# Tidying how the vector engine's gate-mixing helpers (shared expert, shared partial, own experts) chain their link-semaphore waits

A Trainium2 kernel in raw Bass, reviewed for correctness before it was run.

## The reference

~~~python
import numpy as np
import jax
import jax.numpy as jnp
def _softmax(x, axis=-1):
    return jax.nn.softmax(x, axis=axis)
def _gelu(x):
    return jax.nn.gelu(x, approximate=True)
def _silu(x):
    return jax.nn.silu(x)
def _sigmoid(x):
    return jax.nn.sigmoid(x)
def _layernorm(x, axis=-1, eps=1e-5):
    m = jnp.mean(x, axis=axis, keepdims=True)
    v = jnp.var(x, axis=axis, keepdims=True)
    return (x - m) / jnp.sqrt(v + eps)
def _scatter_add(tgt, idx, src, axis=0):
    return tgt.at[idx].add(src)
def _segment_sum(src, seg, n):
    return jax.ops.segment_sum(src, seg, n)
kernel_name = 'mk_dlrm_tower_d1_rec_788a3b'
def setup_inputs(seed: int = 0):
    np.random.seed(seed)
    _w = jnp.asarray
    def _rec_inputs():
        import jax
        import jax.numpy as jnp
        _tk = jax.random.key(seed)
        dense_ctx = jax.random.normal(jax.random.fold_in(_tk, 190), (1024, 16), jnp.float32)
        ids = jnp.stack([jax.random.randint(jax.random.fold_in(_tk, 200 + f), (1024,), 0, v, jnp.int32) for f, v in enumerate([10000, 10000, 10000, 1000, 1000])], axis=1)
        tbl_0 = 0.05 * jax.random.normal(jax.random.fold_in(_tk, 500 + 0), (10000, 1024), jnp.float32)
        tbl_1 = 0.05 * jax.random.normal(jax.random.fold_in(_tk, 500 + 1), (10000, 1024), jnp.float32)
        tbl_2 = 0.05 * jax.random.normal(jax.random.fold_in(_tk, 500 + 2), (10000, 1024), jnp.float32)
        tbl_3 = 0.05 * jax.random.normal(jax.random.fold_in(_tk, 500 + 3), (1000, 1024), jnp.float32)
        tbl_4 = 0.05 * jax.random.normal(jax.random.fold_in(_tk, 500 + 4), (1000, 1024), jnp.float32)
        _rk = jax.random.fold_in(_tk, 7)
        W_top1 = 0.0155946 * jax.random.normal(jax.random.fold_in(_tk, 801), (4112, 512), jnp.float32)
        W_top2 = 0.0441942 * jax.random.normal(jax.random.fold_in(_tk, 802), (512, 256), jnp.float32)
        W_top3 = 0.0625 * jax.random.normal(jax.random.fold_in(_tk, 803), (256, 1), jnp.float32)
        b_top1 = jnp.zeros((512,), jnp.float32)
        b_top2 = jnp.zeros((256,), jnp.float32)
        return dense_ctx, ids, tbl_0, tbl_1, tbl_2, tbl_3, tbl_4, W_top1, b_top1, W_top2, b_top2, W_top3
    dense_ctx, ids, tbl_0, tbl_1, tbl_2, tbl_3, tbl_4, W_top1, b_top1, W_top2, b_top2, W_top3 = _rec_inputs()
    def _L0_rec_setup():
        import jax, jax.numpy as jnp
        import numpy as np
        B, D, H, T, NTE, NSE = (4096, 1024, 1024, 4, 2, 2)
        E = T * NTE + NSE
        K = NTE + NSE
        EXPERT_IN_IDX = np.minimum(np.arange(E) // NTE, T)
        SEL = np.array([[t * NTE + j for j in range(NTE)] + list(range(E - NSE, E)) for t in range(T)])
        def _ple_layer(x, W, b, Gw, Gb, Gsw=None, Gsb=None):
            xe = x[:, EXPERT_IN_IDX, :]
            eo = jax.nn.relu(jnp.einsum('bed,edh->beh', xe, W) + b)
            gates = jax.nn.softmax(jnp.einsum('btd,tdk->btk', x[:, :T, :], Gw) + Gb, axis=-1)
            sel_eo = eo[:, SEL, :]
            task_out = jnp.einsum('btk,btkh->bth', gates, sel_eo)
            if Gsw is None:
                return task_out
            gs = jax.nn.softmax(x[:, T, :] @ Gsw + Gsb, axis=-1)
            shared_out = jnp.einsum('be,beh->bh', gs, eo)
            return jnp.concatenate([task_out, shared_out[:, None, :]], axis=1)
        key = jax.random.key(seed)
        ks = jax.random.split(key, 8)
        s = 0.02
        return {'inputs': jax.random.normal(ks[0], (B, T + 1, D), jnp.float32), 'W0': jax.random.normal(ks[1], (E, D, H), jnp.float32) * s, 'b0': jnp.zeros((E, H), jnp.float32), 'G0w': jax.random.normal(ks[2], (T, D, K), jnp.float32) * s, 'G0b': jnp.zeros((T, K), jnp.float32), 'Gs0w': jax.random.normal(ks[3], (D, E), jnp.float32) * s, 'Gs0b': jnp.zeros((E,), jnp.float32), 'W1': jax.random.normal(ks[4], (E, H, H), jnp.float32) * s, 'b1': jnp.zeros((E, H), jnp.float32), 'G1w': jax.random.normal(ks[5], (T, H, K), jnp.float32) * s, 'G1b': jnp.zeros((T, K), jnp.float32)}
    _L0_rec_all = _L0_rec_setup()
    _L0_rec_in = {k: v for k, v in _L0_rec_all.items() if k in ('W0', 'b0', 'G0w', 'G0b', 'Gs0w', 'Gs0b', 'W1', 'b1', 'G1w', 'G1b', )}
    del _L0_rec_all
    return {
        "dense_ctx": dense_ctx,
        "ids": ids,
        "tbl_0": tbl_0,
        "tbl_1": tbl_1,
        "tbl_2": tbl_2,
        "tbl_3": tbl_3,
        "tbl_4": tbl_4,
        "W_top1": W_top1,
        "b_top1": b_top1,
        "W_top2": W_top2,
        "b_top2": b_top2,
        "W_top3": W_top3,
        "L0_rec_W0": _L0_rec_in["W0"],
        "L0_rec_b0": _L0_rec_in["b0"],
        "L0_rec_G0w": _L0_rec_in["G0w"],
        "L0_rec_G0b": _L0_rec_in["G0b"],
        "L0_rec_Gs0w": _L0_rec_in["Gs0w"],
        "L0_rec_Gs0b": _L0_rec_in["Gs0b"],
        "L0_rec_W1": _L0_rec_in["W1"],
        "L0_rec_b1": _L0_rec_in["b1"],
        "L0_rec_G1w": _L0_rec_in["G1w"],
        "L0_rec_G1b": _L0_rec_in["G1b"],
    }
def reference(dense_ctx, ids, tbl_0, tbl_1, tbl_2, tbl_3, tbl_4, W_top1, b_top1, W_top2, b_top2, W_top3, L0_rec_W0, L0_rec_b0, L0_rec_G0w, L0_rec_G0b, L0_rec_Gs0w, L0_rec_Gs0b, L0_rec_W1, L0_rec_b1, L0_rec_G1w, L0_rec_G1b):
    import jax
    import jax.numpy as jnp
    def _L0_rec_ref(inputs, W0, b0, G0w, G0b, Gs0w, Gs0b, W1, b1, G1w, G1b):
        import jax, jax.numpy as jnp
        import numpy as np
        B, D, H, T, NTE, NSE = (4096, 1024, 1024, 4, 2, 2)
        E = T * NTE + NSE
        K = NTE + NSE
        EXPERT_IN_IDX = np.minimum(np.arange(E) // NTE, T)
        SEL = np.array([[t * NTE + j for j in range(NTE)] + list(range(E - NSE, E)) for t in range(T)])
        def _ple_layer(x, W, b, Gw, Gb, Gsw=None, Gsb=None):
            xe = x[:, EXPERT_IN_IDX, :]
            eo = jax.nn.relu(jnp.einsum('bed,edh->beh', xe, W) + b)
            gates = jax.nn.softmax(jnp.einsum('btd,tdk->btk', x[:, :T, :], Gw) + Gb, axis=-1)
            sel_eo = eo[:, SEL, :]
            task_out = jnp.einsum('btk,btkh->bth', gates, sel_eo)
            if Gsw is None:
                return task_out
            gs = jax.nn.softmax(x[:, T, :] @ Gsw + Gsb, axis=-1)
            shared_out = jnp.einsum('be,beh->bh', gs, eo)
            return jnp.concatenate([task_out, shared_out[:, None, :]], axis=1)
        h = _ple_layer(inputs, W0, b0, G0w, G0b, Gs0w, Gs0b)
        return _ple_layer(h, W1, b1, G1w, G1b)
    e = jnp.stack([tbl_0[ids[:, 0]], tbl_1[ids[:, 1]], tbl_2[ids[:, 2]], tbl_3[ids[:, 3]], tbl_4[ids[:, 4]]], axis=1)
    z = _L0_rec_ref(e, L0_rec_W0, L0_rec_b0, L0_rec_G0w, L0_rec_G0b, L0_rec_Gs0w, L0_rec_Gs0b, L0_rec_W1, L0_rec_b1, L0_rec_G1w, L0_rec_G1b)
    z = z.reshape(z.shape[0], -1)
    h = jnp.concatenate([z, dense_ctx], axis=1)
    h = jnp.maximum(h @ W_top1 + b_top1, 0.0)
    h = jnp.maximum(h @ W_top2 + b_top2, 0.0)
    y = h @ W_top3
    return y
_drawn_inputs = setup_inputs
def setup_inputs(seed=0):
    import zlib
    import numpy as np
    out = dict(_drawn_inputs(seed))
    spreads = {'b_top1': (0.0, 0.1),
     'b_top2': (0.0, 0.1),
     'L0_rec_b0': (0.0, 0.1),
     'L0_rec_G0b': (0.0, 0.8),
     'L0_rec_Gs0b': (0.0, 0.8),
     'L0_rec_b1': (0.0, 0.1),
     'L0_rec_G1b': (0.0, 0.8)}
    factors = {'tbl_0': 8.0,
     'tbl_1': 8.0,
     'tbl_2': 8.0,
     'tbl_3': 8.0,
     'tbl_4': 8.0,
     'L0_rec_W0': 5.092,
     'L0_rec_G0w': 8.0,
     'L0_rec_Gs0w': 8.0,
     'L0_rec_G1w': 8.0}
    for name, (base, spread) in spreads.items():
        noise = np.random.default_rng([zlib.crc32(name.encode()), seed]).standard_normal(out[name].shape)
        drawn = base * np.exp(spread * noise) if base else spread * noise
        out[name] = jnp.asarray(drawn.astype(out[name].dtype))
    for name, factor in factors.items():
        out[name] = (out[name] * factor).astype(out[name].dtype)
    return out
~~~

## The kernel before

This version passed the check below.

Parts that the change does not touch are left out, as marked.

~~~python
from contextlib import ExitStack
import concourse.bass as bass
from concourse import mybir
F32 = mybir.dt.float32
F32R = mybir.dt.float32r
I32 = mybir.dt.int32
ALU = mybir.AluOpType
ACT = mybir.ActivationFunctionType
AX = mybir.AxisListType
P = 128
B = 1024
D = 1024
T = 4
E = 10
KT = D // P
BT = B // P
HALF = 512
K0 = 4
KS = E
F1, F2, DC = 512, 256, 16
PAIRS = KT
UNITS = 2 * PAIRS
PASSES = 2 * T + 1
LAST = UNITS * PASSES
M1 = F1 // P
WM = 2 * P
def dlrm_tower(nc, dense_ctx, ids, tbl, W_top1, b_top1, W_top2, b_top2, W_top3,
               W0, b0, G0w, G0b, Gs0w, Gs0b, W1, b1, G1w, G1b, y):
    with ExitStack() as ctx:
        def sb(name, shape, dt=F32):
            return ctx.enter_context(nc.sbuf_tensor(name, shape, dt))
        def sem(name):
            return ctx.enter_context(nc.semaphore(name))
        eo_dram = nc.dram_tensor("eo_scratch", (2, KT, P, B), F32, kind="Internal").ap()
        part_dram = nc.dram_tensor("part_scratch", (T, KT, P, B), F32, kind="Internal").ap()
        gs_dram = nc.dram_tensor("gs_scratch", (KS, B), F32, kind="Internal").ap()
        g0_dram = nc.dram_tensor("g0_scratch", (T, K0, B), F32, kind="Internal").ap()
        g1_dram = nc.dram_tensor("g1_scratch", (T, K0, B), F32, kind="Internal").ap()
        g0w_dram = nc.dram_tensor("g0w_scratch", (T, K0, D), F32, kind="Internal").ap()
        xh = sb("xh", [P, KT, B], F32R)
        xl = sb("xl", [P, KT, B], F32R)
        A = sb("A", [P, KT, B])
        r_offset = nc.sbuf_base
        R = sb("R", [P, KT, B])
        zh = nc.alloc_sbuf_tensor_at("zh", [P, T, B], F32R, offset=r_offset)
        zl = nc.alloc_sbuf_tensor_at("zl", [P, T, B], F32R, offset=r_offset + T * B * 4)
        G = sb("G", [P, 6, B])
        eo = sb("eo", [P, 4, B])
        sp = sb("sp", [P, 2, B])
        tmp = sb("tmp", [P, B])
        ws = sb("ws", [P, 2, KT * P])
        wh = sb("wh", [P, 2, KT * P], F32R)
# ... lines 53 to 62 left out
        h1 = A[:, 0:M1, :]
        part_tile = [A[:, 6, :], A[:, 7, :], sp[:, 0, :], sp[:, 1, :]]
        g1_tiles = [G[:, 2:4, :], G[:, 4:6, :], A[:, 4:6, :], G[:, 0:2, :]]
        logit_rows = G[:, 0, :]
# ... lines 67 to 70 left out
        gw_first, gw_next = G[:, 0:K0, :], G[:, 2:2 + K0, :]
        bias_rows = eo[:, 0, 0:2 * P]
        g0w_raw, g0w_sorted, g0w_rows = sp[:, 0, 0:P], sp[:, 0, P:2 * P], sp[:, 0, 2 * P:3 * P]
        h2 = sp[:, 0:2, :]
        yrow = G[0:1, 0, :]
        pu = ctx.enter_context(nc.psum_tensor("pu", [P, 2, B], F32))
        pm = ctx.enter_context(nc.psum_tensor("pm", [P, 4, HALF], F32))
        TP_BANK = [2, 3, 0, 1]
# ... lines 79 to 208 left out
        def _(pool):
# ... lines 210 to 231 left out
            def save_eo(j, par):
                for e in range(2):
                    pool.wait_ge(relu_done, 2 * j + e + 1)
                    pool.dma_start(eo_dram[e, j], eo[:, 2 * par + e, :]).then_inc(eo_saved[2 * par + e], 16)
            save_eo(0, 0)
            save_gates(0, KS, gs_dram)
# ... lines 238 to 248 left out
            def load_eo(t, j):
                if not (isinstance(j, int) and t == j == 0):
                    pool.wait_ge(sp_used, PAIRS * t + j)
                for e in range(2):
                    pool.dma_start(sp[:, e, :], eo_dram[e, j]).then_inc(sp_loaded, 16)
            def save_part(t, j, s):
                pool.wait_ge(part_ready, PAIRS * t + j + 1)
                pool.dma_start(part_dram[t, j], sp[:, s, :]).then_inc(part_saved[s], 16)
            for t in range(T):
                load_eo(t, 0)
# ... lines 259 to 298 left out
        def _(act):
# ... lines 300 to 311 left out
            def relu(m, s, slot, step, col):
                act.wait_ge(steps_done, step + 1)
                act.activation(eo[:, slot, :], pu[:, s, :], ACT.Relu, bias=bias[:, col]).then_inc(relu_done, 1)
            def gate_weights(g, raw, K):
                if not (isinstance(g, int) and g == 0):
# ... lines 317 to 533 left out
                        transpose_x(tr_next, 2 * k)
                        transpose_x(tr_next, 2 * k + 1)
                begin(n0)
                if kind == "shared0":
                    for h in range(2):
                        def x_made(k):
                            i = h * KT + k
                            if i + 2 < 2 * KT:
                                transpose_x(0, i + 2)
                            pe.wait_ge(xt_l, i + 1)
                        unit(0, before=x_made, halves=(h,), last=h == 1)
                    for k in range(KT):
                        gate_logits(k)
                    pe.wait_ge(g0w_sort, 1)
                    pe.transpose(pm[:, 0, 0:P], g0w_sorted, ident[:, :]).then_inc(g0w_tr, 1)
                else:
                    unit(0, before=lambda k: pe.wait_ge(*x_ready(k)),
                         after=gates_in_first_unit if kind == "task0" else gate_logits)
                begin(n0 + 1)
                unit(1, after=None if kind == "task0" else gates_in_unit)
                with pe.Fori(1, PAIRS - 1) as j:
                    for e in range(2):
                        begin(n0 + 2 * j + e)
                        unit(e)
                begin(n0 + UNITS - 2)
                unit(0)
                begin(n0 + UNITS - 1)
                unit(1, after=x_read)
            pe.wait_ge(s_ident, 1)
            pe.wait_ge(s_rows, 16 * 5)
            for c, n in ((0, 80), (1, 88)):
                pe.transpose(pu[:, 1, c * HALF:c * HALF + n], bias_rows[0:n, c * P:(c + 1) * P],
                             ident[0:n, 0:n]).then_inc(s_btr, 1)
            transpose_x(0, 0)
            transpose_x(0, 1)
            pe.wait_ge(s_bias, 2)
            one_pass("shared0", 0, 0, 0, KS, None, 2 * KT, 1)
            def task(t, nxt):
                r = t + 1
                one_pass("task0", 2 * t + 1, None, t, K0, lambda k: (xt_l, 2 * KT * r + 2 * k + 2), 2 * KT * r + 14,
                         None)
                one_pass("task1", 2 * t + 2, t + 1, t, K0, lambda k: (xs_l, KT * t + k + 1), 2 * KT * (r + 1), nxt)
            with pe.Fori(0, T - 1) as t:
                task(t, t + 2)
            task(T - 1, None)
            def top_step(j, c, m, first=False):
                rows = DC if first else P
                last = isinstance(j, int) and j == PAIRS
                z = (xh, xl) if last else (zh, zl)
                w = [wide(x, c, WM) for x in (wh, wl)]
                for t in range(1 if first else T):
                    if c == 0 and m == 0:
                        if first:
                            pe.wait_ge(dense_l, 1)
                        else:
                            pe.wait_ge(z_l, T * (j - 1) + t + 1)
                    mm = product(pu[:, m, :], [x[0:rows, t, m * P:(m + 1) * P] for x in w],
                                 (z[0][0:rows, t, :], z[1][0:rows, t, :]), t == 0, first or t == T - 1)
                mm.then_inc(steps_done, 1)
            def top(j, first=False):
                for c in range(2):
                    pe.wait_ge(w_l, LAST + 4 * j + 2 + c + 1)
                    for m in range(2):
                        if c == 0:
                            pe.wait_ge(relu_done, LAST + 2 * j + m + 1)
                        else:
                            pe.wait_ge(top_added, 4 * j + m + 1)
                        top_step(j, c, m, first)
            pe.wait_ge(s_dense, 16)
            for b in range(BT):
                tr = pe.transpose(pm[0:DC, b // 4, (b % 4) * P:(b % 4 + 1) * P], dense[:, b, :], ident[:, :])
            tr.then_inc(dense_tr, 1)
            for e in range(2):
                begin(LAST + e)
                unit(e, before=(lambda k: pe.wait_ge(xs_l, KT * T + k + 1)) if e == 0 else None)
            top(0, first=True)
            with pe.Fori(1, PAIRS) as j:
                for e in range(2):
                    pe.wait_ge(w_l, LAST + 4 * j + e + 1)
                    pe.wait_ge(top_added, 4 * (j - 1) + 3 + e)
                    unit(e)
                top(j)
            for c in range(2):
                pe.wait_ge(w_l, LAST + 4 * PAIRS + c + 1)
                for m in range(2):
                    pe.wait_ge(top_added, 4 * (PAIRS - 1) + 3 + 2 * c + m)
                    top_step(PAIRS, c, m)
            pe.wait_ge(w_l, LAST + 4 * PAIRS + 3)
            w = [wide(x, 0, WM) for x in (wh, wl)]
            for m in range(2):
                pe.wait_ge(top_added, 4 * PAIRS + 3 + m)
                for k in range(M1):
                    if m == 0:
                        pe.wait_ge(h1_l, k + 1)
                    mm = product(pu[:, m, :], [x[:, k, m * P:(m + 1) * P] for x in w],
                                 (zh[:, k, :], zl[:, k, :]), k == 0, k == M1 - 1)
                mm.then_inc(steps_done, 1)
            for k in range(2):
                pe.wait_ge(h2_done, k + 1)
                for h in range(2):
                    mm = pe.matmul(pm[0:1, h, :], bias[:, 166 + k:167 + k], h2[:, k, h * HALF:(h + 1) * HALF],
                                   start=k == 0, stop=k == 1)
            mm.then_inc(y_done, 1)
        @block.vector
        def _(dve):
            def low(out, src, high, done):
                dve.tensor_tensor(out, src, high.bitcast(F32), ALU.subtract).then_inc(done, 1)
            def w_low(n, s, k=slice(0, P), cols=slice(0, KT * P)):
                dve.wait_ge(w_h, n + 1)
                low(wl[k, s, cols], ws[k, s, cols], wh[k, s, cols], w_l)
            def gate_weights(g, raw, K):
                dve.wait_ge(gp_h, g + 1)
                low(gp[:, :, K:2 * K], raw.rearrange("p (k c) -> p k c", c=K), gp[:, :, 0:K], gp_l)
            def x_transposed(r, i):
                dve.wait_ge(xt_h, 2 * KT * r + i + 1)
                k, h = half_tile(r, i)
                cols = slice(h * HALF, (h + 1) * HALF)
                low(xl[:, k, cols], pm[:, TP_BANK[i % 4], :], xh[:, k, cols], xt_l)
            def x_tile(src, r, k):
                dve.wait_ge(xs_h, KT * r + k + 1)
                low(xl[:, k, :], src[:, k, :], xh[:, k, :], xs_l)
            class Links:
                def __init__(self, s, base):
                    self.s, self.n = s, base
                def add(self, ins):
                    ins.then_inc(self.s, 1)
                    self.n = self.n + 1
                    return self.n
                def wait(self, n):
                    dve.wait_ge(self.s, n)
            def softmax(kind, p, g, t, K, b_gates):
                N = K * BT
                L = Links(soft_link, soft_steps(kind, t)[0])
                v = lambda a: a[:, 0:N].rearrange("p (k b) -> p k b", b=BT)
                bias_b = b_gates.unsqueeze(2).to_broadcast([P, K, BT])
                if not (isinstance(p, int) and p == 0):
                    dve.wait_ge(eo_used, PAIRS * p)
                if kind == "task0":
                    dve.wait_ge(logit_link, K0 * BT * (t + 1))
                    L.wait(L.add(dve.tensor_tensor(v(logit), v(logit0), bias_b, ALU.add)))
                else:
                    by_b = pm[:, 2, 0:2 * N].rearrange("p (b k) -> p k b", b=BT)
                    dve.wait_ge(g1_done, g + 1)
                    L.wait(L.add(dve.tensor_copy(v(low_part), by_b[:, K:2 * K, :])))
                    L.wait(L.add(dve.tensor_tensor(v(logit), by_b[:, 0:K, :], v(low_part), ALU.add)))
                    L.wait(L.add(dve.tensor_tensor(v(logit), v(logit), bias_b, ALU.add)))
                L.wait(L.add(dve.tensor_reduce(top, v(logit).rearrange("p k b -> p b k"), AX.X, ALU.max)))
                L.wait(L.add(dve.tensor_tensor(v(logit), v(logit), top.unsqueeze(1).to_broadcast([P, K, BT]),
                                               ALU.subtract)))
                dve.wait_ge(exp_done, p + 1)
                L.wait(L.add(dve.tensor_reduce(total, v(expo).rearrange("p k b -> p b k"), AX.X, ALU.add)))
                L.wait(L.add(dve.reciprocal(inverse, total)))
                L.add(dve.tensor_tensor(v(prob), v(expo), inverse.unsqueeze(1).to_broadcast([P, K, BT]), ALU.mult))
            LOGIT_TILES = [(), (), (0,), (1,), (2, 3), (4, 5), (6, 7), ()]
            def next_logits(r, weights, tmp_free, j, tiles):
                if tiles:
                    dve.wait_ge(tmp_free[0], tmp_free[1] + j)
                for b in tiles:
                    dve.wait_ge(gathered[b], 16 * (r + 2))
                    if b == 0:
                        dve.wait_ge(gw_loaded, 16 * (r + 1))
                    for c in range(K0):
                        n = K0 * BT * r + K0 * b + c
                        if b or c:
                            dve.wait_ge(logit_link, n)
                        dve.tensor_tensor_reduce(tmp[:, :], R[:, b, :], weights[:, c, :], 1.0, 0.0, ALU.mult, ALU.add,
                                                 logit0[:, c * BT + b:c * BT + b + 1]).then_inc(logit_link, 1)
            def one_pass(kind, p, g, t, K, b_gates, body, after, logits=None):
                n0 = UNITS * p
                w_low(n0 + 1, 1)
                if kind == "task0":
                    softmax(kind, p, g, t, K, b_gates)
                    w_low(n0 + 2, 0)
                else:
                    w_low(n0 + 2, 0)
                    softmax(kind, p, g, t, K, b_gates)
                if kind == "shared0":
                    dve.wait_ge(g0w_tr, 1)
                    dve.tensor_copy(g0w_rows, pm[:, 0, 0:P]).then_inc(g0w_row, 1)
                def pair(j, par):
                    w_low(n0 + 2 * j + 1, 1)
                    body(j - 1, 1 - par, lambda: w_low(n0 + 2 * j + 2, 0))
                if logits is None:
                    pairs(dve, pair)
                else:
                    for j in range(1, PAIRS):
                        pair(j, j % 2)
                        logits(j, LOGIT_TILES[j])
                after()
            def wait_logits(r, j):
                done = sum(len(LOGIT_TILES[i]) for i in range(j + 1))
                if done:
                    dve.wait_ge(logit_link, K0 * (BT * r + done))
            def shared0(j, par, weights=lambda: None):
                L = Links(s0_link, 2 * j)
                if j:
                    dve.wait_ge(eo_used, j)
                wait_logits(0, j)
                dve.wait_ge(gs_loaded, 16)
                dve.wait_ge(relu_done, 2 * j + 2)
                a = L.add(dve.tensor_tensor(A[:, j, :], eo[:, 2 * par, :], G[:, 4, :], ALU.mult))
                b = L.add(dve.tensor_tensor(tmp[:, :], eo[:, 2 * par + 1, :], G[:, 5, :], ALU.mult))
                L.wait(b)
                dve.tensor_tensor(A[:, j, :], A[:, j, :], tmp[:, :], ALU.add).then_inc(eo_used, 1)
                weights()
            def from_shared(t, j):
                L = Links(sp_link, 2 * (PAIRS * t + j))
                dve.wait_ge(gk_loaded, 16 * (t + 1))
                dve.wait_ge(sp_loaded, 32 * (PAIRS * t + j + 1))
                L.add(dve.tensor_tensor(R[:, j, :], sp[:, 0, :], G[:, 2, :], ALU.mult))
                b = L.add(dve.tensor_tensor(sp[:, 1, :], sp[:, 1, :], G[:, 3, :], ALU.mult))
                L.wait(b)
                dve.tensor_tensor(R[:, j, :], R[:, j, :], sp[:, 1, :], ALU.add).then_inc(sp_used, 1)
            def own_first(t, j, par, L):
                dve.wait_ge(relu_done, UNITS * (2 * t + 1) + 2 * j + 1)
                dve.wait_ge(g_loaded, 16 * (2 * t + 1))
                dve.wait_ge(gs_loaded, 16 * (t + 2))
                dve.wait_ge(eo_used, PAIRS * (2 * t + 1) + j)
                a = L.add(dve.tensor_tensor(tmp[:, :], eo[:, 2 * par, :], G[:, 0, :], ALU.mult))
                L.wait(a)
                L.add(dve.tensor_tensor(eo[:, 2 * par, :], eo[:, 2 * par, :], G[:, 4, :], ALU.mult))
                dve.wait_ge(sp_used, PAIRS * t + j + 1)
                L.add(dve.tensor_tensor(R[:, j, :], R[:, j, :], tmp[:, :], ALU.add))
            def own_second(t, j, par, L):
                dve.wait_ge(relu_done, UNITS * (2 * t + 1) + 2 * j + 2)
                L.wait(L.n)
                a = L.add(dve.tensor_tensor(tmp[:, :], eo[:, 2 * par + 1, :], G[:, 1, :], ALU.mult))
                L.wait(a)
                dve.tensor_tensor(R[:, j, :], R[:, j, :], tmp[:, :], ALU.add).then_inc(h_ready, 1)
                L.add(dve.tensor_tensor(eo[:, 2 * par + 1, :], eo[:, 2 * par + 1, :], G[:, 5, :], ALU.mult))
            def to_shared(t, j, par, L):
                L.add(dve.tensor_tensor(A[:, j, :], A[:, j, :], eo[:, 2 * par, :], ALU.add))
                L.wait(L.n)
                dve.tensor_tensor(A[:, j, :], A[:, j, :], eo[:, 2 * par + 1, :], ALU.add).then_inc(eo_used, 1)
            def task0(t):
                def body(j, par, weights):
                    L = Links(gate_link, 6 * (PAIRS * t + j))
                    if isinstance(j, int) and j == 0:
                        from_shared(t, j)
                    own_first(t, j, par, L)
                    own_second(t, j, par, L)
                    if isinstance(j, int) and j == 0:
                        weights()
                    to_shared(t, j, par, L)
                    if not (isinstance(j, int) and j == 0):
                        weights()
                    from_shared(t, j + 1)
                return body
            def task0_end(t):
                j, par = PAIRS - 1, 1
                def go():
                    L = Links(gate_link, 6 * (PAIRS * t + j))
                    gate_weights(t + 1, raw(graw1, t), K0)
                    for k in range(4):
                        x_tile(R, t, k)
                    own_first(t, j, par, L)
                    for k in range(4, KT - 1):
                        x_tile(R, t, k)
                    own_second(t, j, par, L)
                    x_tile(R, t, KT - 1)
                    to_shared(t, j, par, L)
                return go
            def task1(t, logits):
                def body(j, par, weights=lambda: None):
                    dve.wait_ge(g_loaded, 16 * (2 * t + 2))
                    dve.wait_ge(relu_done, UNITS * (2 * t + 2) + 2 * j + 2)
                    if logits:
                        wait_logits(t + 1, j)
                    dve.wait_ge(eo_used, PAIRS * (2 * t + 2) + j)
                    if not (isinstance(j, int) and j == 0):
                        dve.wait_ge(part_ready, PAIRS * t + j)
                    if not (isinstance(j, int) and j < 2):
                        dve.wait_ge(part_saved[par], 16 * (PAIRS // 2) * t + 8 * (j - par))
                    dve.tensor_tensor(sp[:, par, :], eo[:, 2 * par, :], G[:, 0, :], ALU.mult)
                    dve.tensor_tensor(tmp[:, :], eo[:, 2 * par + 1, :], G[:, 1, :], ALU.mult).then_inc(eo_used, 1)
                    dve.wait_ge(eo_used, PAIRS * (2 * t + 2) + j + 1)
                    dve.tensor_tensor(sp[:, par, :], sp[:, par, :], tmp[:, :], ALU.add).then_inc(part_ready, 1)
                    weights()
                return body
            def raw(g, t):
                return g[:, bass.ds(t * (KT * K0), KT * K0)]
            for c, n in ((0, 80), (1, 88)):
                dve.wait_ge(s_btr, c + 1)
                dve.tensor_copy(bias[:, c * 80:c * 80 + n], pu[:, 1, c * HALF:c * HALF + n]).then_inc(s_bias, 1)
            w_low(0, 0)
            for i in range(2 * KT):
                x_transposed(0, i)
            dve.wait_ge(s_graw, 16)
            gate_weights(0, graws[:, :], KS)
            dve.wait_ge(s_g0w, 16)
            dve.tensor_copy(g0w_sorted.rearrange("p (t c k) -> p t c k", t=T, c=K0),
                            g0w_raw.rearrange("p (t k c) -> p t c k", t=T, c=K0)).then_inc(g0w_sort, 1)
            dve.wait_ge(s_gb, 16 * 3)
            def shared0_end():
                for i in range(2 * KT):
                    x_transposed(1, i)
                shared0(PAIRS - 1, 1)
            one_pass("shared0", 0, 0, 0, KS, gb[:, 2 * T * K0:2 * T * K0 + KS], shared0, shared0_end,
                     lambda j, tiles: next_logits(0, gw_first, (eo_used, 0), j, tiles))
            def task(t, last):
                one_pass("task0", 2 * t + 1, None, t, K0, gb[:, bass.ds(t * K0, K0)], task0(t), task0_end(t))
                body = task1(t, not last)
                def task1_end():
                    if last:
                        for k in range(KT):
                            x_tile(A, T, k)
                    else:
                        for i in range(2 * KT):
                            x_transposed(t + 2, i)
                    body(PAIRS - 1, 1)
                one_pass("task1", 2 * t + 2, t + 1, t, K0, gb[:, bass.ds((T + t) * K0, K0)], body, task1_end,
                         None if last else
                         lambda j, tiles: next_logits(t + 1, gw_next, (part_ready, PAIRS * t), j, tiles))
            with dve.Fori(0, T - 1) as t:
                task(t, False)
            task(T - 1, True)
            w_low(LAST + 1, 1)
            def z_first(j, par, t):
                L = Links(z_link, 2 * (T * j + t))
                if t:
                    L.wait(L.n)
                elif isinstance(j, int) and j == 0:
                    dve.wait_ge(part_ready, PAIRS * T)
                else:
                    dve.wait_ge(z_raw, T * j)
                dve.wait_ge(relu_done, LAST + 2 * j + 1)
                dve.wait_ge(part_loaded[t], 16 * (j + 1))
                dve.wait_ge(g1_loaded[t], 16)
                L.wait(L.add(dve.tensor_tensor(tmp[:, :], eo[:, 2 * par, :], g1_tiles[t][:, 0, :], ALU.mult)))
                L.add(dve.tensor_tensor(part_tile[t], part_tile[t], tmp[:, :], ALU.add))
            def z_second(j, par, t):
                dve.wait_ge(relu_done, LAST + 2 * j + 2)
                if t:
                    dve.wait_ge(z_raw, T * j + t)
                else:
                    dve.wait_ge(z_link, 2 * T * (j + 1))
                dve.tensor_tensor(tmp[:, :], eo[:, 2 * par + 1, :], g1_tiles[t][:, 1, :], ALU.mult).then_inc(z_used, 1)
                dve.wait_ge(z_used, T * j + t + 1)
                dve.tensor_tensor(part_tile[t], part_tile[t], tmp[:, :], ALU.add).then_inc(z_raw, 1)
            def add_top(j, m):
                dve.wait_ge(steps_done, LAST + 6 * j + 2 + m + 1)
                if isinstance(j, int) and j == 0:
                    dve.wait_ge(xs_l, KT * (T + 1))
                    dve.tensor_copy(h1[:, m, :], pu[:, m % 2, :]).then_inc(top_added, 1)
                else:
                    dve.wait_ge(top_added, 4 * j + m - 3)
                    dve.tensor_tensor(h1[:, m, :], pu[:, m % 2, :], h1[:, m, :], ALU.add).then_inc(top_added, 1)
            def split_z(j):
                last = isinstance(j, int) and j == PAIRS - 1
                zh_, zl_ = (xh, xl) if last else (zh, zl)
                for t in range(T):
                    dve.wait_ge(z_h, T * j + t + 1)
                    low(zl_[:, t, :], part_tile[t], zh_[:, t, :], z_l)
            rows = dict(k=slice(0, DC), cols=slice(0, WM))
            dve.wait_ge(dense_h, 1)
            low(zl[0:DC, 0, :].rearrange("p (h c) -> p h c", h=2), pm[0:DC, 0:2, :],
                zh[0:DC, 0, :].rearrange("p (h c) -> p h c", h=2), dense_l)
            w_low(LAST + 2, 0, **rows)
            for t in range(T):
                z_first(0, 0, t)
            w_low(LAST + 3, 1, **rows)
            for c in range(2):
                add_top(0, 2 * c)
                add_top(0, 2 * c + 1)
                z_second(0, 0, c)
                w_low(LAST + 4 + c, c)
            z_second(0, 0, 2)
            z_second(0, 0, 3)
            split_z(0)
            def last_pair(j, par):
                n = LAST + 4 * j
                last = isinstance(j, int) and j == PAIRS - 1
                w_low(n + 2, 0)
                for t in range(T):
                    z_first(j, par, t)
                w_low(n + 3, 1)
                z_second(j, par, 0)
                z_second(j, par, 1)
                add_top(j, 0)
                z_second(j, par, 2)
                add_top(j, 1)
                w_low(n + 4, 0)
                z_second(j, par, 3)
                if last:
                    split_z(j)
                add_top(j, 2)
                add_top(j, 3)
                w_low(n + 5, 1)
                if not last:
                    split_z(j)
            pairs(dve, last_pair)
            for m in range(M1):
                dve.wait_ge(steps_done, LAST + 6 * PAIRS + m + 1)
                dve.wait_ge(top_added, 4 * (PAIRS - 1) + m + 1)
                dve.tensor_tensor(h1[:, m, :], pu[:, m % 2, :], h1[:, m, :], ALU.add).then_inc(top_added, 1)
                if m == 1:
                    w_low(LAST + 4 * PAIRS + 2, 0)
                dve.wait_ge(top_added, 4 * PAIRS + m + 1)
                dve.tensor_scalar(eo[:, m, :], h1[:, m, :], bias[:, 160 + m:161 + m], 0.0, ALU.add,
                                  ALU.max).then_inc(h1_relu, 1)
                dve.wait_ge(h1_relu, m + 1)
                dve.wait_ge(h1_h, m + 1)
                low(zl[:, m, :], eo[:, m, :], zh[:, m, :], h1_l)
_TABLES = ['tbl_0', 'tbl_1', 'tbl_2', 'tbl_3', 'tbl_4']
_FIRST = ['dense_ctx', 'ids']
_REST = ['W_top1', 'b_top1', 'W_top2', 'b_top2', 'W_top3', 'L0_rec_W0', 'L0_rec_b0', 'L0_rec_G0w', 'L0_rec_G0b',
         'L0_rec_Gs0w', 'L0_rec_Gs0b', 'L0_rec_W1', 'L0_rec_b1', 'L0_rec_G1w', 'L0_rec_G1b']
def kernel(**inputs):
    import numpy as _np
    import concourse.bacc as _bacc
    from concourse import mybir as _mybir
    from concourse.bass_utils import run_bass_kernel_spmd as _run
    nc = _bacc.Bacc("TRN2", target_bir_lowering=False, num_devices=1)
    arrays, args = {}, {}
    for name in _FIRST + _TABLES + _REST:
        a = _np.ascontiguousarray(inputs[name])
        arrays[f"in_{name}"] = a
        args[name] = nc.dram_tensor(f"in_{name}", a.shape, _mybir.dt.from_np(a.dtype), kind="ExternalInput").ap()
    y = nc.dram_tensor("y", (1024, 1), _mybir.dt.float32, kind="ExternalOutput").ap()
    dlrm_tower(nc, *[args[n] for n in _FIRST], [args[n] for n in _TABLES], *[args[n] for n in _REST], y)
    r = _run(nc, [arrays], core_ids=[0])
    return r.results[0]["y"]
~~~

## The change

The vector-engine helpers that mix expert outputs with their gates order their dependent steps through a small `Links` counter on a semaphore. The edit folds each pair "keep the returned count, then wait on it" into one nested `L.wait(L.add(...))`, the form that `softmax` and `z_first` already use. It also drops a name in `shared0` that nothing read. The instruction stream and every semaphore value are meant to stay as they were.

~~~diff
--- before.py
+++ after.py
@@ -730,36 +730,32 @@
                     dve.wait_ge(eo_used, j)
                 wait_logits(0, j)
                 dve.wait_ge(gs_loaded, 16)
                 dve.wait_ge(relu_done, 2 * j + 2)
-                a = L.add(dve.tensor_tensor(A[:, j, :], eo[:, 2 * par, :], G[:, 4, :], ALU.mult))
-                b = L.add(dve.tensor_tensor(tmp[:, :], eo[:, 2 * par + 1, :], G[:, 5, :], ALU.mult))
-                L.wait(b)
+                L.add(dve.tensor_tensor(A[:, j, :], eo[:, 2 * par, :], G[:, 4, :], ALU.mult))
+                L.wait(L.add(dve.tensor_tensor(tmp[:, :], eo[:, 2 * par + 1, :], G[:, 5, :], ALU.mult)))
                 dve.tensor_tensor(A[:, j, :], A[:, j, :], tmp[:, :], ALU.add).then_inc(eo_used, 1)
                 weights()
             def from_shared(t, j):
                 L = Links(sp_link, 2 * (PAIRS * t + j))
                 dve.wait_ge(gk_loaded, 16 * (t + 1))
                 dve.wait_ge(sp_loaded, 32 * (PAIRS * t + j + 1))
                 L.add(dve.tensor_tensor(R[:, j, :], sp[:, 0, :], G[:, 2, :], ALU.mult))
-                b = L.add(dve.tensor_tensor(sp[:, 1, :], sp[:, 1, :], G[:, 3, :], ALU.mult))
-                L.wait(b)
+                L.wait(L.add(dve.tensor_tensor(sp[:, 1, :], sp[:, 1, :], G[:, 3, :], ALU.mult)))
                 dve.tensor_tensor(R[:, j, :], R[:, j, :], sp[:, 1, :], ALU.add).then_inc(sp_used, 1)
             def own_first(t, j, par, L):
                 dve.wait_ge(relu_done, UNITS * (2 * t + 1) + 2 * j + 1)
                 dve.wait_ge(g_loaded, 16 * (2 * t + 1))
                 dve.wait_ge(gs_loaded, 16 * (t + 2))
                 dve.wait_ge(eo_used, PAIRS * (2 * t + 1) + j)
-                a = L.add(dve.tensor_tensor(tmp[:, :], eo[:, 2 * par, :], G[:, 0, :], ALU.mult))
-                L.wait(a)
+                L.wait(L.add(dve.tensor_tensor(tmp[:, :], eo[:, 2 * par, :], G[:, 0, :], ALU.mult)))
                 L.add(dve.tensor_tensor(eo[:, 2 * par, :], eo[:, 2 * par, :], G[:, 4, :], ALU.mult))
                 dve.wait_ge(sp_used, PAIRS * t + j + 1)
                 L.add(dve.tensor_tensor(R[:, j, :], R[:, j, :], tmp[:, :], ALU.add))
             def own_second(t, j, par, L):
                 dve.wait_ge(relu_done, UNITS * (2 * t + 1) + 2 * j + 2)
                 L.wait(L.n)
-                a = L.add(dve.tensor_tensor(tmp[:, :], eo[:, 2 * par + 1, :], G[:, 1, :], ALU.mult))
-                L.wait(a)
+                L.wait(L.add(dve.tensor_tensor(tmp[:, :], eo[:, 2 * par + 1, :], G[:, 1, :], ALU.mult)))
                 dve.tensor_tensor(R[:, j, :], R[:, j, :], tmp[:, :], ALU.add).then_inc(h_ready, 1)
                 L.add(dve.tensor_tensor(eo[:, 2 * par + 1, :], eo[:, 2 * par + 1, :], G[:, 5, :], ALU.mult))
             def to_shared(t, j, par, L):
                 L.add(dve.tensor_tensor(A[:, j, :], A[:, j, :], eo[:, 2 * par, :], ALU.add))
~~~

## The check

The check is the build for the chip, then a run in the instruction-level simulator with its race detector on. The run must end, and the outputs must be finite and agree with the reference within bounds. The ways it can end:

A. it passes
B. a data race: two accesses to the same memory (SBUF, PSUM or DRAM) that nothing orders, a PSUM bank conflict among them
C. a semaphore race: a wait that different increments can meet, or an increment or clear that is not ordered with a wait and can change what the wait sees
D. deadlock or hang: instructions wait on each other for ever, whether the build finds the cycle, the simulator stops, or the run times out
E. NaN or inf turns up in an output or on the way
F. wrong values: finite, but they differ from the reference by more than the check allows
G. a read of memory that was never written or still holds another tile's data, or an access out of bounds
H. the build refuses the kernel: no space, an operand or instruction that the hardware rules do not allow, or a check of the builder such as low-precision accumulation
I. the chip stops the program with an error

## The review, before the run

**What changed.** Only `shared0`, `from_shared`, `own_first` and `own_second` on the vector engine are edited. Buffers, shapes, dtypes, gate columns and all the other engines' streams are the same text as in the passing version. The question is whether each rewritten line emits the same instructions in the same order with the same wait value.

**Evaluation order of `L.wait(L.add(ins))`.** Python builds the `tensor_tensor` first. `add` then attaches `then_inc(self.s, 1)`, advances `self.n` and returns it, and only then does `wait` emit `wait_ge(self.s, n)`. This matches `a = L.add(...)` followed by `L.wait(a)`. No old pair had an instruction between the `add` that gave the awaited value and its `wait`, so nothing moves across a wait.

**`shared0`.** The base is `2 * j`. The A product takes the link to `2j+1` and the `tmp` product to `2j+2`. The old code waited on `b`, which is `2j+2`. The new code waits on the return value of the second `add`, also `2j+2`. The dropped `a` was never read. The sum into `A[:, j, :]` still follows both products. Reuse of `tmp` by the next trip and by `next_logits` still rests on `eo_used`, incremented by that sum.

**`from_shared`.** The base is `2 * (PAIRS * t + j)`, with two adds per call and a wait at base+2 before `R += sp[:, 1, :]`. It is called once for j = 0 and then as `from_shared(t, j + 1)`, so eight times per task. That makes 16 increments, which matches the next task's base of `16 * (t + 1)`. `sp_used` still sits on the last add, which frees `sp` for `load_eo`.

**`own_first` / `own_second` / `to_shared`.** The base is `6 * (PAIRS * t + j)`.
- `own_first` adds three: the `tmp` product (base+1, waited), the in-place `eo` scaling (base+2), and the R sum (base+3).
- `own_second` waits at `L.n` = base+3 before it overwrites `tmp`. It then adds the second `tmp` product (base+4, waited) and the second `eo` scaling (base+5).
- `to_shared` adds one (base+6) and waits on it.

The total is six, as the base formula needs. The wait at base+1 still separates the read of `eo[:, 2 * par, :]` from its in-place scaling. The wait at base+4 does the same for `eo[:, 2 * par + 1, :]` and covers `tmp` before the R sum.

**State shared through `L`.** One `Links` object is passed through the three helpers, in `task0` and in `task0_end`. `self.n` advances in `add` exactly as before, so the later `L.wait(L.n)` calls see the same values.

**Loop variables.** Inside `Fori`, `t` or `j` are runtime expressions and the count is an expression. The same expression object goes to `wait_ge`, whether or not a local name held it. `z_first` already nests the calls with a runtime `j` on `z_link`, and `softmax` does so with a runtime pass number, both in the version that built and ran.

**Stray uses of the names.** After the edit no line in the four functions reads `a` or `b`. They were plain locals and no inner closure captured them.

**Races and semaphores.** The increments on `s0_link`, `sp_link`, `gate_link`, `eo_used`, `sp_used` and `h_ready` stay on the same instructions. No wait is gained or lost.

**PSUM, DMA, numerics, space.** None of the edited lines touches a PSUM tile, issues a DMA or alters an operand, so values are bit-identical and allocation is unchanged.

**Least trusted place.** `own_second` has two waits close together, `L.wait(L.n)` and then the folded one. If the fold had swallowed the first, `tmp` would be overwritten while the R sum still reads it. Both are present.

Chances: A 97%, B 1%, C 0.5%, D 0.5%, E 0.1%, F 0.4%, G 0.1%, H 0.3%, I 0.1%.

Forecast: A

## The result

The version passed the check.

## Which parts matter

Each of these was run through the same check:

- the change without its part at lines 734 to 736 (from `a = L.add(dve.tensor_tensor(A[:, j, :], eo[:, 2 * par, :], G[:, 4, :],`) of the kernel before: passed the check
- the change without its part at lines 744 to 745 (from `b = L.add(dve.tensor_tensor(sp[:, 1, :], sp[:, 1, :], G[:, 3, :], ALU.`) of the kernel before: passed the check
- the change without its part at lines 752 to 753 (from `a = L.add(dve.tensor_tensor(tmp[:, :], eo[:, 2 * par, :], G[:, 0, :], `) of the kernel before: passed the check

## Why

The change alters Python spelling and nothing in the emitted program. `Links.add` attaches the increment, runs `self.n = self.n + 1` and returns `self.n`. `Links.wait` issues `dve.wait_ge(self.s, n)`. In the old text each saved count that was waited on went straight into the next line's `L.wait`, with no instruction between. `L.wait(L.add(...))` evaluates its argument first, so it emits the same instruction, increment and wait, in the same order and with the same number.

**`shared0`.** `Links(s0_link, 2 * j)` starts at 2j. The A product raises it to 2j+1 and the `tmp` product to 2j+2. The wait wraps the `tmp` product, so the sum into `A[:, j, :]` starts only after both have completed. Reuse of `tmp` on the next trip is held by `dve.wait_ge(eo_used, j)`, which the sum increments. The dropped `a` was never read.

A small slip here would have been to wrap the first product instead. The wait would then be at 2j+1, and the sum could read `tmp` before it is written. That is a race on one engine, and the Trainium skill's "VectorE: DVE Perf Modes" page says the drain between Vector instructions does not make such a read safe (this variant: not run).

**`from_shared`.** The base is `2 * (PAIRS * t + j)`, with two adds per call. Eight calls per task give 16 increments, which is the step of the base from one t to the next. The wait at base+2 stands before the sum that reads `sp[:, 1, :]` and `R[:, j, :]`.

A slip that added a third increment after the wait would have broken later trips. With three per call, the first call ends at 3. On the second call its first product alone would bring the count to 4, so the wait for 4 would pass before the `sp` product is done (not run).

**`own_first`, `own_second`, `to_shared`.** One `L` runs through all three, from base `6 * (PAIRS * t + j)`.
- `own_first` waits at base+1, so the read of `eo[:, 2 * par, :]` ends before that slot is scaled in place, and `tmp` is ready. Its scaling and R sum make base+2 and base+3.
- `own_second` keeps its separate `L.wait(L.n)` at base+3. This orders the first R sum's read of `tmp` before the second product overwrites it, orders the two R sums, and makes the first scaling visible to `to_shared`.
- The folded wait in `own_second` is at base+4 and covers the second `tmp` product. The second scaling makes base+5.
- `to_shared` makes base+6 and waits for it, which covers the second scaling too. Six increments per trip match the base formula.

The nearest slip would have been to treat the two waits in `own_second` as duplicates and keep only the folded one. `tmp` would then be overwritten with nothing ordering it after the first R sum's read (not run).

**What the runs decide.** The kernel before passed, and so did the full change. Leaving out the `shared0`, `from_shared` or `own_first` part in turn also passed. So each of those folds can be present or absent without effect on the verdict, which fits a change that emits the same stream.

No run is shown with only the `own_second` fold left out. No printed listing compares the emitted instructions of the two versions either. That they are the same follows from reading `Links`, not from a tool's output.

## On a chip

No run on a chip is shown, so a simulator pass leaves open how the dense increments in this kernel behave there. The Trainium skill's "VectorE: DVE Perf Modes" page reports a known trn2 bug in which high-rate semaphore increments from one engine can deadlock another. The change neither adds nor removes an increment, so by the code that exposure is as it was before.

## The review in hindsight

The review forecast a pass, and that was right. The deciding step was the evaluation order: "Python builds the `tensor_tensor` first. `add` then attaches `then_inc(self.s, 1)`, advances `self.n` and returns it, and only then does `wait` emit `wait_ge(self.s, n)`." It joined this to the check that no instruction stood between any old `add` and its `wait`.

The counts supported it: 2j+2 in `shared0`, 16 per task on `sp_link`, and six per trip on `gate_link`. It picked `own_second` as the least trusted place, since two waits stand close together there and only one was folded, and it confirmed that `L.wait(L.n)` remains. It also closed the question of runtime loop variables by pointing at `softmax` and `z_first`, which already used the nested form in the version that passed. There is no real flaw to name.

## What to carry to other kernels

When an edit folds a saved semaphore count into a nested call, read the helper's body and check three things: the argument is emitted before the wait, no instruction stood between the two old lines, and the wait wraps the same increment as before. Then recount the increments per trip against the base formula, since one too many or too few puts the waits of later trips on that semaphore out of step. Where two waits stand side by side, check that both survive, because on the Vector engine program order alone does not make a dependent read safe.
